# A change to a kernel

A Trainium2 kernel in Tile for eight cores. Each change is traced through the code before it is run; then its result is given, and at the end why.

## The inputs

From the reference program:

~~~python
kernel_name = 'mk_adaln_d1_jaxref_r8_d33931'
~~~

The reference program's inputs, by name, type and shape, before any split over the cores:

~~~text
L0_attn_x: bfloat16 [2, 1024, 256]
L0_attn_weight_qkv: bfloat16 [3072, 256]
L0_attn_weight_proj: bfloat16 [256, 2048]
L0_ffn_SU_ug: bfloat16 [256]
L0_ffn_SU_dp: bfloat16 [1024]
L0_ffn_Wscale_ug: bfloat16 [2048]
L0_ffn_Wscale_dp: bfloat16 [256]
L0_ffn_W_up: bfloat16 [1024, 256]
L0_ffn_W_gate: bfloat16 [1024, 256]
L0_ffn_W_down: bfloat16 [256, 1024]
L0_c: bfloat16 [2, 256]
L0_wmod: bfloat16 [256, 1536]
~~~

## The kernel

This version passes the check below. Lines that stand in the diff are not repeated here, as marked.

~~~python
# ... lines 1 to 3 stand in the diff
from concourse import mybir
BF = mybir.dt.bfloat16
F32 = mybir.dt.float32
# ... lines 7 to 19 stand in the diff
        "L0_ffn_W_gate": (all8, None),
        "L0_ffn_W_down": (all8, None),
    }
def _hadamard(n):
    h = np.ones((1, 1), np.float32)
    while h.shape[0] < n:
# ... lines 26 to 32 stand in the diff
    sel = np.zeros((128, 4, 128), np.float32)
    for r in range(8):
# ... lines 35 to 368 stand in the diff
~~~

## The check

Each version is built for the chip and then run in the instruction-level simulator with its race detector on. The run must end, and the outputs must be finite and agree with the reference within bounds. A version can fail by a data race, a semaphore race, a deadlock, NaN or inf, wrong values, a read of memory that it has not written, or a refusal by the build. The simulator fills memory that was never written with NaN and refuses most reads of bytes that still belong to an earlier tile. Tile gives a tile its slot at its first write; tiles of one tag take their slots in the order in which the code first writes them, while other ready work may be reordered; a deadlock over slots is found when the kernel is built. The race detector takes semaphore waits and drains, with what follows from them, as order. Queue order serves between TensorE's matmuls and transposes, except in the row-tile case below; on another engine it does not order a compute instruction's write after an earlier compute instruction's read, whatever the distance. It also counts as data races, when nothing orders them, two engines on one PSUM bank and 32-partition quadrant, reads included; two matmuls from different row tiles of one tiling mode into one bank and quadrant; and two Pool instructions in which different Q7 cores both read or both write the same 16 partitions, the cores being counted from each operand's start partition. A wait on an engine's compute instruction covers its earlier compute instructions. Most reads of SBUF or PSUM bytes last written under another tensor's name are refused, padding included.

## Change 1, to the kernel above

~~~diff
--- before.py
+++ after.py
@@ -1,3 +1,4 @@
+import contextlib
 import numpy as np
 import ml_dtypes
 import concourse.bass as bass
@@ -7,13 +8,13 @@
 ALU = mybir.AluOpType
 ACTF = mybir.ActivationFunctionType
 G8 = [list(range(8))]
-D = 128
 SCALE = 1.0 / float(np.sqrt(128.0))
 def input_shard_spec():
     all8 = ("core_a", "core_b", "hbm")
     grp = ("core_b", "hbm")
     return {
         "L0_attn_x": ("core_a", None, None),
+        "L0_c": ("core_a", None),
         "L0_attn_weight_qkv": (grp, None),
         "L0_attn_weight_proj": (None, grp),
         "L0_ffn_W_up": (all8, None),
@@ -26,7 +27,6 @@
         h = np.block([[h, h], [h, -h]])
     return h
 def _consts():
-    ident = np.eye(128, dtype=np.float32)
     had = _hadamard(128)
     k = np.arange(128)
     mask = np.where(k[None, :] >= k[:, None], 3.0e38, 0.0).astype(np.float32)
@@ -35,334 +35,426 @@
         for p in range(16):
             for blk in range(4):
                 sel[r * 16 + p, blk, (r // 4) * 64 + blk * 16 + p] = 1.0
-    return np.concatenate([ident, had, -had, mask, sel.reshape(128, 512)], axis=1).astype(ml_dtypes.bfloat16)
+    return np.concatenate([mask, had, -had, sel.reshape(128, 512)], axis=1).astype(ml_dtypes.bfloat16)
 def kernel(tc, ins, outs):
     nc = tc.nc
-    x = ins["L0_attn_x"]
     out = outs[0]
+    iddram = nc.inline_tensor(np.eye(128, dtype=np.float32).astype(ml_dtypes.bfloat16), name="kident")
     cdram = nc.inline_tensor(_consts(), name="kconsts")
-    import contextlib
-    es = contextlib.ExitStack()
-    with es:
+    with contextlib.ExitStack() as es:
         cp = es.enter_context(tc.tile_pool(name="const", bufs=1))
         wk = es.enter_context(tc.tile_pool(name="work", bufs=2))
         pp = es.enter_context(tc.tile_pool(name="pp", bufs=4))
-        psS = es.enter_context(tc.psum_pool(name="psS", bufs=2))
-        psO = es.enter_context(tc.psum_pool(name="psO", bufs=1))
+        psS = es.enter_context(tc.psum_pool(name="psS", bufs=3))
+        psO = es.enter_context(tc.psum_pool(name="psO", bufs=3))
         psM = es.enter_context(tc.psum_pool(name="psM", bufs=2))
-        def smallps(name="m"):
-            return psM.tile([128, 512], F32, name=name, tag="m")
+        es.enter_context(tc.manual_schedule())
+        def mps(name="m", dt=F32, w=512):
+            return psM.tile([128, w], dt, name=name, tag="m")
+        def sps(name="s", dt=F32, w=512):
+            return psS.tile([128, w], dt, name=name, tag="s")
+        def ops(name="o", dt=F32, w=258):
+            return psO.tile([128, w], dt, name=name, tag="o")
         xt = cp.tile([128, 8, 256], BF, name="xt")
-        xr = x[0].rearrange("(t p) f -> p t f", p=128)
-        for j in range(4):
-            nc.sync.dma_start(out=xt[:, 2 * j:2 * j + 2, :], in_=xr[:, 2 * j:2 * j + 2, :])
-        kc = cp.tile([128, 1024], BF, name="kc")
-        nc.scalar.dma_start(out=kc[:], in_=cdram[:, :])
-        ident = kc[:, 0:128]
+        xr = ins["L0_attn_x"][0].rearrange("(t p) f -> p t f", p=128)
+        cc2 = cp.tile([128, 2], BF, name="cc2")
+        ident = cp.tile([128, 128], BF, name="ident")
+        wm = cp.tile([128, 2, 1536], BF, name="wm")
+        wmr = ins["L0_wmod"].rearrange("(t p) f -> p t f", p=128)
+        wq = cp.tile([128, 6, 256], BF, name="wq")
+        kc = cp.tile([128, 896], BF, name="kc")
+        mask = kc[:, 0:128]
         had = kc[:, 128:256]
         nhad = kc[:, 256:384]
-        mask = kc[:, 384:512]
-        sel = kc[:, 512:1024].rearrange("p (b t) -> p b t", b=4)
-        wq = cp.tile([128, 6, 256], BF, name="wq")
-        nc.scalar.dma_start(out=wq[:], in_=ins["L0_attn_weight_qkv"].rearrange("(t p) f -> p t f", p=128))
-        wm = cp.tile([128, 2, 1536], BF, name="wm")
-        wmr = ins["L0_wmod"].rearrange("(t p) f -> p t f", p=128)
-        pid = nc.gpsimd.partition_id()
-        rows = cp.tile([24, 128], BF, name="rows")
-        cr = ins["L0_c"]
-        nc.gpsimd.dma_start(out=rows[0:4, :], in_=cr.rearrange("b (t f) -> (b t) f", f=128))
-        bsel = pid // 4
-        crr = cr.rearrange("b (t f) -> (b t) f", f=128)
-        nc.gpsimd.dma_start(out=rows[4:6, :], in_=crr[bass.ds(bsel * 2, 2), :])
-        nc.gpsimd.dma_start(out=wm[:, :, 0:512], in_=wmr[:, :, 0:512])
-        ws = ins["L0_ffn_Wscale_ug"].rearrange("(t f) -> t f", f=128)
-        nc.gpsimd.dma_start(out=rows[6:7, :], in_=ws[bass.ds(pid, 1), :])
-        nc.gpsimd.dma_start(out=rows[7:8, :], in_=ws[bass.ds(pid + 8, 1), :])
-        nc.sync.dma_start(out=rows[8:16, :], in_=ins["L0_ffn_SU_dp"].rearrange("(t f) -> t f", f=128))
-        nc.sync.dma_start(out=rows[16:18, :], in_=ins["L0_ffn_SU_ug"].rearrange("(t f) -> t f", f=128))
-        nc.sync.dma_start(out=rows[18:20, :], in_=ins["L0_ffn_Wscale_dp"].rearrange("(t f) -> t f", f=128))
-        nc.gpsimd.dma_start(out=wm[:, :, 512:1536], in_=wmr[:, :, 512:1536])
+        sel = kc[:, 384:896].rearrange("p (b t) -> p b t", b=4)
+        rows = cp.tile([14, 128], BF, name="rows")
         wug = cp.tile([128, 2, 256], BF, name="wug")
+        wdn = cp.tile([32, 1024], BF, name="wdn")
+        wp = cp.tile([128, 2, 512], BF, name="wp")
+        nc.sync.dma_start(out=xt[:, 0:2, :], in_=xr[:, 0:2, :])
+        nc.sync.dma_start(out=cc2[:], in_=ins["L0_c"][0].rearrange("(t p) -> p t", p=128))
+        nc.sync.dma_start(out=wm[:, :, 0:512], in_=wmr[:, :, 0:512])
+        nc.sync.dma_start(out=ident[:], in_=iddram[:, :])
+        nc.sync.dma_start(out=xt[:, 2:4, :], in_=xr[:, 2:4, :])
+        nc.sync.dma_start(out=wq[:], in_=ins["L0_attn_weight_qkv"].rearrange("(t p) f -> p t f", p=128))
+        nc.sync.dma_start(out=xt[:, 4:8, :], in_=xr[:, 4:8, :])
+        nc.sync.dma_start(out=kc[:], in_=cdram[:, :])
+        nc.sync.dma_start(out=wm[:, :, 512:1536], in_=wmr[:, :, 512:1536])
+        nc.sync.dma_start(out=rows[0:8, :], in_=ins["L0_ffn_SU_dp"].rearrange("(t f) -> t f", f=128))
+        nc.sync.dma_start(out=rows[8:10, :], in_=ins["L0_ffn_SU_ug"].rearrange("(t f) -> t f", f=128))
+        nc.sync.dma_start(out=rows[10:12, :], in_=ins["L0_ffn_Wscale_dp"].rearrange("(t f) -> t f", f=128))
+        pid = nc.sync.partition_id()
+        ws = ins["L0_ffn_Wscale_ug"].rearrange("(u t f) -> u t f", u=2, f=128)
+        nc.sync.dma_start(out=rows[12:14, :], in_=ws[:, bass.ds(pid, 1), :].rearrange("u t f -> (u t) f"))
+        nc.sync.dma_start(out=wp[:], in_=ins["L0_attn_weight_proj"].rearrange("(t p) f -> p t f", p=128))
         nc.sync.dma_start(out=wug[:, 0, :], in_=ins["L0_ffn_W_up"][:, :])
         nc.sync.dma_start(out=wug[:, 1, :], in_=ins["L0_ffn_W_gate"][:, :])
-        wdn = cp.tile([32, 1024], BF, name="wdn")
         nc.sync.dma_start(out=wdn[:], in_=ins["L0_ffn_W_down"][:, :])
-        wp = cp.tile([128, 2, 512], BF, name="wp")
-        nc.sync.dma_start(out=wp[:], in_=ins["L0_attn_weight_proj"].rearrange("(t p) f -> p t f", p=128))
-        nhalf = cp.tile([128, 8], F32, name="nhalf")
-        nc.gpsimd.memset(nhalf[:], -0.5)
-        ones = cp.tile([128, 128], BF, name="ones")
-        nc.vector.memset(ones[:], 1.0)
+        wrm = cp.tile([128, 512], BF, name="wrm")
+        nc.vector.memset(wrm[:], 0.0)
+        tl = cp.tile([128, 1], F32, name="tl")
+        nc.scalar.activation(tl[:], wrm[:, 0:1], ACTF.Tanh)
         vS = cp.tile([128, 8, 130], BF, name="vS")
         nc.vector.memset(vS[:, :, 128:130], 1.0)
-        ps = psM.tile([128, 512], BF, name="rt", tag="m")
-        nc.tensor.transpose(ps[:, 0:20], rows[0:20, :], kc[0:20, 0:20])
-        vec = cp.tile([128, 20], F32, name="vec")
-        nc.vector.tensor_copy(vec[:], ps[:, 0:20])
-        th = cp.tile([128, 6], F32, name="th")
-        nc.scalar.activation(th[:], vec[:, 0:6], ACTF.Tanh, scale=0.5)
-        sc1 = cp.tile([128, 6], F32, name="sc1")
-        nc.vector.scalar_tensor_tensor(sc1[:], th[:], 1.0, vec[:, 0:6], ALU.add, ALU.mult)
-        scT = cp.tile([128, 2, 3], BF, name="scT")
-        nc.vector.tensor_scalar(scT[:].rearrange("p t b -> p b t"), sc1[:].rearrange("p (b t) -> p b t", t=2), 0.5, None, ALU.mult)
-        scB = cp.tile([128, 2, 2, 64], BF, name="scB")
-        nc.gpsimd.tensor_copy(scB[:], scT[:, :, 0:2].unsqueeze(3).broadcast_to([128, 2, 2, 64]))
-        modT = cp.tile([128, 10, 3], F32, name="modT")
-        for part, blks in ((0, range(0, 4)), (1, range(4, 10))):
-            ps = smallps()
-            for n, o in enumerate(blks):
-                for t in range(2):
-                    nc.tensor.matmul(ps[:, 3 * n:3 * n + 3], lhsT=wm[:, t, o * 128:o * 128 + 128], rhs=scT[:, t, :], start=(t == 0), stop=(t == 1))
-            n = len(blks)
-            o0 = blks[0]
-            nc.vector.tensor_copy(modT[:, o0:o0 + n, :], ps[:, 0:3 * n].rearrange("p (o b) -> p o b", b=3))
-            if part == 0:
-                g1a = cp.tile([128, 2], F32, name="g1a")
-                nc.vector.tensor_scalar(g1a[:], modT[:, 2:4, 2], 1.0, None, ALU.add)
-        wqT = cp.tile([128, 2, 768], BF, name="wqT")
-        for t in range(2):
-            ps = psS.tile([128, 1024], BF, name="wt", tag="s")
-            for m in range(6):
-                nc.tensor.transpose(ps[:, m * 128:m * 128 + 128], wq[:, m, t * 128:t * 128 + 128], ident)
-            if t == 0:
-                nc.scalar.copy(wqT[:, t, :], ps[:, 0:768])
-            else:
-                nc.vector.tensor_copy(wqT[:, t, :], ps[:, 0:768])
+        def warm(n, w=512):
+            ps = mps("warm")
+            for _ in range(n):
+                nc.tensor.matmul(ps[:, 0:w], lhsT=wrm[:, 0:128], rhs=wrm[:, 0:w], start=True, stop=True)
+        warm(10)
         stats = cp.tile([128, 8, 6], F32, name="stats")
         mv = cp.tile([128, 8, 2], F32, name="mv")
         rstd = cp.tile([128, 8], F32, name="rstd")
-        ve = cp.tile([128, 8], F32, name="ve")
+        nmr = cp.tile([128, 8], F32, name="nmr")
         xn = cp.tile([128, 8, 256], BF, name="xn")
         hT = cp.tile([128, 2, 1024], BF, name="hT")
         qT = cp.tile([128, 8, 4, 128], BF, name="qT")
         kT = cp.tile([128, 1024], BF, name="kT")
-        def ln_pair(j):
+        wqT = cp.tile([128, 2, 768], BF, name="wqT")
+        modT = cp.tile([128, 12], F32, name="modT")
+        g1a = cp.tile([128, 2], F32, name="g1a")
+        def ln_stats(j):
             for t in (2 * j, 2 * j + 1):
                 nc.vector.bn_stats(stats[:, t, :], xt[:, t, :])
+            for t in (2 * j, 2 * j + 1):
                 nc.vector.bn_aggr(mv[:, t, :], stats[:, t, :])
             s = slice(2 * j, 2 * j + 2)
-            nc.vector.tensor_scalar(ve[:, s], mv[:, s, 1], 1e-5, None, ALU.add)
-            nc.gpsimd.tensor_tensor(rstd[:, s], ve[:, s], nhalf[:, s], ALU.pow)
-            for t in (2 * j, 2 * j + 1):
-                nc.vector.tensor_scalar(xn[:, t, :], xt[:, t, :], mv[:, t, 0:1], rstd[:, t:t + 1], ALU.subtract, ALU.mult)
-            ps = psM.tile([128, 2, 256], BF, name="xT", tag="m")
-            for f in range(2):
-                for u in range(2):
-                    nc.tensor.transpose(ps[:, f, u * 128:u * 128 + 128], xn[:, 2 * j + u, f * 128:f * 128 + 128], ident)
-            for f in range(2):
-                dst = hT[:, f, j * 256:j * 256 + 256]
-                if f == 0:
-                    nc.scalar.activation(dst, ps[:, f, :], ACTF.Identity, scale=g1a[:, f:f + 1], bias=modT[:, f, 2:3])
-                else:
-                    nc.vector.tensor_scalar(dst, ps[:, f, :], g1a[:, f:f + 1], modT[:, f, 2:3], ALU.mult, ALU.add)
-        def qkv_half(hf):
+            nc.gpsimd.tensor_scalar(rstd[:, s], mv[:, s, 1], 1e-5, -0.5, ALU.add, ALU.pow)
+        def ln_norm(j):
+            t0, t1 = 2 * j, 2 * j + 1
+            nc.vector.scalar_tensor_tensor(nmr[:, t1:t1 + 1], mv[:, t1, 0:1], -1.0, rstd[:, t1:t1 + 1], ALU.mult, ALU.mult)
+            nc.scalar.activation(xn[:, t1, :], xt[:, t1, :], ACTF.Identity, scale=rstd[:, t1:t1 + 1], bias=nmr[:, t1:t1 + 1])
+            nc.vector.tensor_scalar(xn[:, t0, :], xt[:, t0, :], mv[:, t0, 0:1], rstd[:, t0:t0 + 1], ALU.subtract, ALU.mult)
+        def ln_transpose(j):
+            ps = mps("xT", BF)
+            for u in range(2):
+                for f in range(2):
+                    nc.tensor.transpose(ps[:, f * 256 + u * 128:f * 256 + u * 128 + 128], xn[:, 2 * j + u, f * 128:f * 128 + 128], ident[:])
+            nc.scalar.activation(hT[:, 0, j * 256:j * 256 + 256], ps[:, 0:256], ACTF.Identity, scale=g1a[:, 0:1], bias=modT[:, 0:1])
+            nc.vector.tensor_scalar(hT[:, 1, j * 256:j * 256 + 256], ps[:, 256:512], g1a[:, 1:2], modT[:, 1:2], ALU.mult, ALU.add)
+        def k_half(hf):
             tok = slice(hf * 512, hf * 512 + 512)
-            ps = psS.tile([128, 1024], F32, name="kv", tag="s")
+            ps = sps("k")
             for t in range(2):
-                nc.tensor.matmul(ps[:, 0:512], lhsT=wqT[:, t, 512:640], rhs=hT[:, t, tok], start=(t == 0), stop=(t == 1))
+                nc.tensor.matmul(ps[:], lhsT=wqT[:, t, 512:640], rhs=hT[:, t, tok], start=(t == 0), stop=(t == 1))
+            nc.vector.tensor_copy(kT[:, tok], ps[:])
+        def q_half(hf, h):
+            tok = slice(hf * 512, hf * 512 + 512)
+            ps = sps("q")
+            for t in range(2):
+                nc.tensor.matmul(ps[:], lhsT=wqT[:, t, h * 128:h * 128 + 128], rhs=hT[:, t, tok], start=(t == 0), stop=(t == 1))
+            dst = qT[:, 4 * hf:4 * hf + 4, h, :]
+            src = ps[:].rearrange("p (b q) -> p b q", b=4)
+            if h % 2 == 0:
+                nc.scalar.copy(dst, src)
+            else:
+                nc.vector.tensor_copy(dst, src)
+        def v_half(hf):
+            ps = sps("v")
             for m in range(4):
                 for t in range(2):
-                    nc.tensor.matmul(ps[:, 512 + m * 128:640 + m * 128], lhsT=hT[:, t, hf * 512 + m * 128:hf * 512 + m * 128 + 128], rhs=wqT[:, t, 640:768], start=(t == 0), stop=(t == 1))
-            nc.vector.tensor_copy(kT[:, tok], ps[:, 0:512])
-            nc.scalar.copy(vS[:, 4 * hf:4 * hf + 4, 0:128], ps[:, 512:1024].rearrange("p (m d) -> p m d", m=4))
-            for pr in range(2):
-                ps = psS.tile([128, 1024], F32, name="q", tag="s")
-                for h in range(2):
-                    for t in range(2):
-                        hh = 2 * pr + h
-                        nc.tensor.matmul(ps[:, h * 512:h * 512 + 512], lhsT=wqT[:, t, hh * 128:hh * 128 + 128], rhs=hT[:, t, tok], start=(t == 0), stop=(t == 1))
-                dst = qT[:, 4 * hf:4 * hf + 4, 2 * pr:2 * pr + 2, :].rearrange("p b h q -> p h b q")
-                src = ps[:].rearrange("p (h b q) -> p h b q", h=2, b=4)
-                if pr == 0:
-                    nc.scalar.copy(dst, src)
-                else:
-                    nc.vector.tensor_copy(dst, src)
-        for j in range(2):
-            ln_pair(j)
-        qkv_half(0)
-        for j in range(2, 4):
-            ln_pair(j)
-        qkv_half(1)
-        dg = cp.tile([128, 2, 128], BF, name="dg")
-        for u in range(2):
-            nc.vector.tensor_scalar(dg[:, u, :], ident, vec[:, 6 + u:7 + u], None, ALU.mult)
-        ps = smallps()
+                    nc.tensor.matmul(ps[:, m * 128:m * 128 + 128], lhsT=hT[:, t, hf * 512 + m * 128:hf * 512 + m * 128 + 128], rhs=wqT[:, t, 640:768], start=(t == 0), stop=(t == 1))
+            nc.scalar.copy(vS[:, 4 * hf:4 * hf + 4, 0:128], ps[:].rearrange("p (m d) -> p m d", m=4))
+        ln_stats(0)
+        ch = cp.tile([128, 2], F32, name="ch")
+        nc.vector.tensor_scalar(ch[:], cc2[:], 0.5, None, ALU.mult)
+        th = cp.tile([128, 2], F32, name="th")
+        nc.scalar.activation(th[:], cc2[:], ACTF.Tanh, scale=0.5)
+        scT = cp.tile([128, 2], BF, name="scT")
+        nc.vector.scalar_tensor_tensor(scT[:], th[:], 1.0, ch[:], ALU.add, ALU.mult)
+        ps = mps("mod1")
+        for o in range(4):
+            for t in range(2):
+                nc.tensor.matmul(ps[:, o:o + 1], lhsT=wm[:, t, o * 128:o * 128 + 128], rhs=scT[:, t:t + 1], start=(t == 0), stop=(t == 1))
+        ln_norm(0)
+        ln_stats(1)
+        nc.vector.tensor_scalar(g1a[:], ps[:, 2:4], 1.0, None, ALU.add)
+        nc.vector.tensor_copy(modT[:, 0:4], ps[:, 0:4])
+        ln_transpose(0)
+        ln_norm(1)
         for t in range(2):
-            for u in range(2):
-                nc.tensor.matmul(ps[:, t * 256 + u * 128:t * 256 + u * 128 + 128], lhsT=wug[:, u, t * 128:t * 128 + 128], rhs=dg[:, u, :], start=True, stop=True)
-        wt1 = cp.tile([128, 2, 256], BF, name="wt1")
-        nc.scalar.copy(wt1[:], ps[:].rearrange("p (t f) -> p t f", t=2))
-        pay = cp.tile([128, 768], BF, name="pay")
-        ps = smallps()
-        for a in range(2):
-            for t in range(2):
-                nc.tensor.matmul(ps[:, a * 256:a * 256 + 256], lhsT=(nhad if a == 1 and t == 1 else had), rhs=wt1[:, t, :], start=(t == 0), stop=(t == 1))
-        for a in range(2):
-            nc.vector.tensor_scalar(pay[:, a * 256:a * 256 + 256], ps[:, a * 256:a * 256 + 256], vec[:, 16 + a:17 + a], 1.0 / 16.0, ALU.mult, ALU.mult)
-        ps = psM.tile([128, 256], BF, name="wdt", tag="m")
-        for b in range(8):
-            nc.tensor.transpose(ps[:, b * 32:b * 32 + 32], wdn[:, b * 128:b * 128 + 128], kc[0:32, 0:32])
-        wd1 = cp.tile([128, 256], BF, name="wd1")
-        nc.scalar.copy(wd1[:], ps[:])
-        ps = smallps()
-        nc.tensor.matmul(ps[:, 0:256], lhsT=had, rhs=wd1[:], start=True, stop=True)
-        bt = [cp.tile([128, 8, 32], F32, name="bt%d" % s) for s in range(4)]
-        nc.scalar.mul(bt[0][:].rearrange("p b o -> p (b o)"), ps[:, 0:256], 1.0 / 64.0)
-        for s in range(3):
-            src = bt[s][:].rearrange("p (a c d) o -> p c a (d o)", c=2, d=1 << s)
-            dst = bt[s + 1][:].rearrange("p (a c d) o -> p c a (d o)", c=2, d=1 << s)
-            nc.vector.tensor_add(dst[:, 0], src[:, 0], src[:, 1])
-            nc.vector.tensor_sub(dst[:, 1], src[:, 0], src[:, 1])
-        nc.vector.tensor_tensor(pay[:, 512:768].rearrange("p (b o) -> p b o", b=8), bt[3][:], vec[:, 8:16].unsqueeze(2).broadcast_to([128, 8, 32]), ALU.mult)
-        wall = cp.tile([128, 8, 768], BF, name="wall")
-        with tc.collective(replica_groups=G8, shared_outs=[wall[:]], sems=1) as cc:
-            (recv,) = cc.sems
-            inc = cc.remote_dma_broadcast_einops(wall[:], pay[:], remote_sem=recv, repeat="R p f -> S p R f")
-            cc.wait_inc(recv, inc, acquire=[wall[:]])
+            ps = ops("wt", BF, 768)
+            for m in range(6):
+                nc.tensor.transpose(ps[:, m * 128:m * 128 + 128], wq[:, m, t * 128:t * 128 + 128], ident[:])
+            if t == 0:
+                nc.scalar.copy(wqT[:, t, :], ps[:])
+            else:
+                nc.vector.tensor_copy(wqT[:, t, :], ps[:])
+        ln_transpose(1)
+        ln_stats(2)
+        k_half(0)
+        q_half(0, 0)
+        q_half(0, 1)
+        ln_norm(2)
+        ln_stats(3)
+        q_half(0, 2)
+        q_half(0, 3)
+        ln_transpose(2)
+        ln_norm(3)
+        v_half(0)
+        vec = cp.tile([128, 14], F32, name="vec")
+        def t_vec():
+            ps = mps("vt", BF, 16)
+            nc.tensor.transpose(ps[:, 0:14], rows[:], ident[0:14, 0:14])
+            nc.vector.tensor_copy(vec[:], ps[:, 0:14])
         def clamp_gate(dst, src, tmp):
             nc.vector.tensor_scalar(tmp, src, 0.0, 2.0, ALU.is_ge, ALU.mult)
             nc.vector.tensor_scalar(tmp, tmp, -1.0, None, ALU.add)
             nc.vector.tensor_tensor(dst, src, tmp, ALU.mult)
             nc.vector.scalar_tensor_tensor(dst, dst, 0.25, tmp, ALU.max, ALU.mult)
-        ga = cp.tile([128, 2], F32, name="ga")
-        gt = cp.tile([128, 2], F32, name="gt")
-        clamp_gate(ga[:], modT[:, 4:6, 2], gt[:])
+        gate = cp.tile([128, 12], F32, name="gate")
+        gtmp = cp.tile([128, 12], F32, name="gtmp")
         dga = cp.tile([128, 2, 128], BF, name="dga")
-        for t in range(2):
-            nc.vector.tensor_scalar(dga[:, t, :], ident, ga[:, t:t + 1], None, ALU.mult)
+        pay = cp.tile([128, 784], BF, name="pay")
+        payx = pay[:, 768:776].bitcast(F32)
+        def t_mod():
+            ps = mps("mod2")
+            for o in range(4, 12):
+                for t in range(2):
+                    nc.tensor.matmul(ps[:, o:o + 1], lhsT=wm[:, t, o * 128:o * 128 + 128], rhs=scT[:, t:t + 1], start=(t == 0), stop=(t == 1))
+            nc.vector.tensor_copy(modT[:, 4:12], ps[:, 4:12])
+            clamp_gate(gate[:, 4:12], modT[:, 4:12], gtmp[:, 4:12])
+            for t in range(2):
+                nc.vector.tensor_scalar(dga[:, t, :], ident[:], gate[:, 4 + t:5 + t], None, ALU.mult)
+        def t_payx():
+            nc.vector.tensor_scalar(payx[:, 0:2], modT[:, 8:10], 1.0, None, ALU.add)
+            nc.vector.tensor_copy(payx[:, 2:4], modT[:, 6:8])
+            gw = wk.tile([128, 2], F32, name="gw")
+            nc.vector.tensor_mul(gw[:], gate[:, 10:12], vec[:, 10:12])
+            nc.vector.tensor_copy(pay[:, 776:778], gw[:])
+            nc.vector.tensor_tensor(pay[:, 778:780], gw[:], pay[:, 776:778], ALU.subtract)
         wpT = cp.tile([128, 4, 256], BF, name="wpT")
-        for pr in range(2):
-            ps = smallps()
+        def t_wp(pr):
+            ps = mps("wpt")
             for h in range(2):
                 for t in range(2):
                     nc.tensor.matmul(ps[:, h * 256 + t * 128:h * 256 + t * 128 + 128], lhsT=wp[:, t, (2 * pr + h) * 128:(2 * pr + h) * 128 + 128], rhs=dga[:, t, :], start=True, stop=True)
-            nc.scalar.copy(wpT[:, 2 * pr:2 * pr + 2, :], ps[:].rearrange("p (h f) -> p h f", h=2))
-        g1b = cp.tile([128, 2, 2], F32, name="g1b")
-        nc.vector.tensor_scalar(g1b[:], modT[:, 8:10, 0:2], 1.0, None, ALU.add)
-        dws = cp.tile([128, 2, 128], BF, name="dws")
-        for t in range(2):
-            nc.vector.tensor_scalar(dws[:, t, :], ident, vec[:, 18 + t:19 + t], None, ALU.mult)
-        ps = smallps()
-        for t in range(2):
-            nc.tensor.matmul(ps[:, 0:256], lhsT=scB[:, t].rearrange("p b q -> p (b q)"), rhs=wm[:, t, 1280:1536], start=(t == 0), stop=(t == 1))
-        for t in range(2):
-            nc.tensor.matmul(ps[:, 256 + t * 128:384 + t * 128], lhsT=ones[:], rhs=dws[:, t, :], start=True, stop=True)
-        gb0 = cp.tile([128, 512], F32, name="gb0")
-        nc.scalar.copy(gb0[:], ps[:])
+            nc.vector.tensor_copy(wpT[:, 2 * pr:2 * pr + 2, :], ps[:].rearrange("p (h f) -> p h f", h=2))
+        dg = cp.tile([128, 2, 128], BF, name="dg")
+        wt1 = cp.tile([128, 2, 256], BF, name="wt1")
+        wd1 = cp.tile([128, 256], BF, name="wd1")
+        bt = [cp.tile([128, 8, 32], F32, name="bt%d" % s) for s in range(4)]
+        wall = cp.tile([128, 8, 784], BF, name="wall")
+        def t_dg():
+            for u in range(2):
+                nc.vector.tensor_scalar(dg[:, u, :], ident[:], vec[:, 12 + u:13 + u], None, ALU.mult)
+        def t_wt1():
+            ps = mps("wt1p")
+            for t in range(2):
+                for u in range(2):
+                    nc.tensor.matmul(ps[:, t * 256 + u * 128:t * 256 + u * 128 + 128], lhsT=wug[:, u, t * 128:t * 128 + 128], rhs=dg[:, u, :], start=True, stop=True)
+            nc.vector.tensor_copy(wt1[:], ps[:].rearrange("p (t f) -> p t f", t=2))
+        def t_wdt():
+            ps = mps("wdt", BF, 256)
+            for b in range(8):
+                nc.tensor.transpose(ps[:, b * 32:b * 32 + 32], wdn[:, b * 128:b * 128 + 128], ident[0:32, 0:32])
+            nc.vector.tensor_copy(wd1[:], ps[:])
+        def t_wh():
+            ps = mps("wh")
+            for a in range(2):
+                for t in range(2):
+                    nc.tensor.matmul(ps[:, a * 256:a * 256 + 256], lhsT=(nhad if a == 1 and t == 1 else had), rhs=wt1[:, t, :], start=(t == 0), stop=(t == 1))
+            for a in range(2):
+                nc.vector.tensor_scalar(pay[:, a * 256:a * 256 + 256], ps[:, a * 256:a * 256 + 256], vec[:, 8 + a:9 + a], 1.0 / 16.0, ALU.mult, ALU.mult)
+        def t_wdh():
+            ps = mps("wdh", F32, 256)
+            nc.tensor.matmul(ps[:], lhsT=had, rhs=wd1[:], start=True, stop=True)
+            nc.vector.tensor_scalar(bt[0][:].rearrange("p b o -> p (b o)"), ps[:], 1.0 / 64.0, None, ALU.mult)
+            for s in range(3):
+                src = bt[s][:].rearrange("p (a c d) o -> p c a (d o)", c=2, d=1 << s)
+                dst = bt[s + 1][:].rearrange("p (a c d) o -> p c a (d o)", c=2, d=1 << s)
+                nc.gpsimd.tensor_tensor(dst[:, 0], src[:, 0], src[:, 1], ALU.add)
+                nc.gpsimd.tensor_tensor(dst[:, 1], src[:, 0], src[:, 1], ALU.subtract)
+            nc.gpsimd.tensor_tensor(pay[:, 512:768].rearrange("p (b o) -> p b o", b=8), bt[3][:], vec[:, 0:8].unsqueeze(2).broadcast_to([128, 8, 32]), ALU.mult)
+        def exch(dst, src, **pat):
+            with tc.collective(replica_groups=G8, shared_outs=[dst], sems=1) as cc:
+                (recv,) = cc.sems
+                inc = cc.remote_dma_broadcast_einops(dst, src, remote_sem=recv, **pat)
+                cc.wait_inc(recv, inc, acquire=[dst])
+        def t_wgather():
+            exch(wall[:], pay[:], repeat="R p f -> S p R f")
         GB = cp.tile([128, 256], F32, name="GB")
-        gbt = cp.tile([128, 256], F32, name="gbt")
-        clamp_gate(GB[:], gb0[:, 0:256], gbt[:])
-        nc.vector.tensor_mul(GB[:], GB[:], gb0[:, 256:512])
-        lsum = cp.tile([128, 8, 4], F32, name="lsum")
-        def attn_block(i, part, slot):
-            o = psO.tile([128, 2, 512], F32, name="o", tag="o")
-            n = i + 1
-            pairs = [(k, min(k + 2, n)) for k in range(0, n, 2)]
-            for k0, k1 in pairs:
-                s = psS.tile([128, 1024], F32, name="s", tag="s")
-                for k in range(k0, k1):
-                    nc.tensor.matmul(s[:, (k - k0) * 512:(k - k0) * 512 + 512], lhsT=kT[:, k * 128:k * 128 + 128], rhs=qT[:, i].rearrange("p h q -> p (h q)"), start=True, stop=True)
-                w = (k1 - k0) * 512
-                p = pp.tile([128, 1024], BF, name="p", tag="p")
-                nc.scalar.activation(p[:, 0:w], s[:, 0:w], ACTF.Exp, scale=SCALE)
-                if k1 == n:
-                    dsl = p[:, w - 512:w].rearrange("p (h q) -> p h q", h=4)
-                    nc.vector.tensor_tensor(dsl, dsl, mask.unsqueeze(1).broadcast_to([128, 4, 128]), ALU.min)
-                for k in range(k0, k1):
-                    for h in range(4):
-                        nc.tensor.matmul(o[:, h // 2, (h % 2) * 129:(h % 2) * 129 + 129], lhsT=p[:, (k - k0) * 512 + h * 128:(k - k0) * 512 + h * 128 + 128], rhs=vS[:, k, 0:129], start=(k == 0 and h % 2 == 0), stop=(k == n - 1 and h % 2 == 1), skip_group_check=True)
-            ov = o[:, :, 0:258].rearrange("p j (h d) -> p j h d", h=2)
-            nc.vector.tensor_copy(lsum[:, i].rearrange("p (j h) -> p j h", j=2), ov[:, :, :, 128])
-            rl = wk.tile([128, 4], F32, name="rl", tag="rl")
-            nc.vector.reciprocal(rl[:], lsum[:, i])
-            on = wk.tile([128, 4, 128], BF, name="on", tag="on")
-            for j in range(2):
-                nc.vector.tensor_tensor(on[:, 2 * j:2 * j + 2, :], ov[:, j, :, 0:128], rl[:, 2 * j:2 * j + 2].unsqueeze(2).broadcast_to([128, 2, 128]), ALU.mult)
-            pt = psM.tile([128, 4, 128], BF, name="oT", tag="m")
+        gcol = cp.tile([128, 2, 4, 64], BF, name="gcol")
+        def t_gcol():
+            for b in range(2):
+                nc.gpsimd.tensor_copy(gcol[:, b], wall[:, 4 * b, 776:780].unsqueeze(2).broadcast_to([128, 4, 64]))
+        def t_GB():
+            ps = mps("gb", F32, 256)
+            for b in range(2):
+                for t in range(2):
+                    for hl in range(2):
+                        nc.tensor.matmul(ps[64 * b:64 * b + 64, t * 128:t * 128 + 128], lhsT=gcol[:, b, 2 * hl + t, :], rhs=ident[:], start=(hl == 0), stop=(hl == 1))
+            nc.scalar.copy(GB[:], ps[:])
+        rl = cp.tile([128, 8, 4], F32, name="rl")
+        part = [cp.tile([128, 4, 256], BF, name="part%d" % c) for c in range(2)]
+        rec = [cp.tile([128, 1024], BF, name="rec%d" % c) for c in range(2)]
+        order = [3, 0, 1, 2, 4, 5, 6, 7]
+        units = []
+        for i in order:
+            ks = [i] + list(range(i))
+            for n, k in enumerate(ks):
+                units.append((i, k, n == 0, n == len(ks) - 1))
+        P = {}
+        O = {}
+        def emit_qk(u):
+            i, k, first, last = units[u]
+            s = sps()
+            nc.tensor.matmul(s[:], lhsT=kT[:, k * 128:k * 128 + 128], rhs=qT[:, i].rearrange("p h q -> p (h q)"), start=True, stop=True)
+            p = pp.tile([128, 4, 128], BF, name="p", tag="p")
+            nc.scalar.activation(p[:].rearrange("p h q -> p (h q)"), s[:], ACTF.Exp, scale=SCALE)
+            if k == i:
+                nc.vector.tensor_tensor(p[:], p[:], mask.unsqueeze(1).broadcast_to([128, 4, 128]), ALU.min)
+            P[u] = p
+        def emit_pv(u):
+            i, k, first, last = units[u]
+            if first:
+                O[i] = [ops(), ops()]
+            p = P.pop(u)
             for h in range(4):
-                nc.tensor.transpose(pt[:, h, :], on[:, h, :], ident)
+                o = O[i][h // 2]
+                nc.tensor.matmul(o[:, (h % 2) * 129:(h % 2) * 129 + 129], lhsT=p[:, h, :], rhs=vS[:, k, 0:129], start=(first and h % 2 == 0), stop=(last and h % 2 == 1), skip_group_check=True)
+            if last:
+                on = wk.tile([128, 4, 128], BF, name="on", tag="on")
+                for j in range(2):
+                    ov = O[i][j][:].rearrange("p (h d) -> p h d", h=2)
+                    nc.vector.reciprocal(rl[:, i, 2 * j:2 * j + 2], ov[:, :, 128])
+                    nc.vector.tensor_tensor(on[:, 2 * j:2 * j + 2, :], ov[:, :, 0:128], rl[:, i, 2 * j:2 * j + 2].unsqueeze(2).broadcast_to([128, 2, 128]), ALU.mult)
+                return on
+        def emit_tr(i, on):
+            pt = mps("oT", BF)
+            for h in range(4):
+                nc.tensor.transpose(pt[:, h * 128:h * 128 + 128], on[:, h, :], ident[:])
             ot = wk.tile([128, 4, 128], BF, name="ot", tag="ot")
-            nc.vector.tensor_copy(ot[:], pt[:])
-            pj = smallps("pj")
+            nc.scalar.copy(ot[:].rearrange("p h q -> p (h q)"), pt[:])
+            return ot
+        def emit_proj(i, ot):
+            pj = mps("pj", F32, 256)
             for h in range(4):
-                nc.tensor.matmul(pj[:, 0:256], lhsT=ot[:, h, :], rhs=wpT[:, h, :], start=(h == 0), stop=(h == 3))
-            nc.vector.scalar_tensor_tensor(part[:, slot, :], xt[:, i, :], 0.25, pj[:, 0:256], ALU.mult, ALU.add)
-        def exchange(part, recvt):
-            with tc.collective(replica_groups=G8, shared_outs=[recvt[:]], sems=1) as cc:
-                (recv,) = cc.sems
-                inc = cc.remote_dma_broadcast_einops(recvt[:], part[:].rearrange("p b f -> p (b f)"), remote_sem=recv, rearrange="R (S p) f -> S (R p) f")
-                cc.wait_inc(recv, inc, acquire=[recvt[:]])
-        def ffn(recvt, c):
-            px = smallps("x1")
-            rv = recvt[:].rearrange("p (b f) -> p b f", b=4)
-            for b in range(4):
-                nc.tensor.matmul(px[:, 0:256], lhsT=sel[:, b, :], rhs=rv[:, b, :], start=(b == 0), stop=(b == 3))
-            x1 = wk.tile([128, 256], F32, name="x1", tag="x1")
-            nc.scalar.copy(x1[:], px[:, 0:256])
-            st = wk.tile([128, 6], F32, name="st", tag="st")
-            m2 = wk.tile([128, 2], F32, name="m2", tag="m2")
-            nc.vector.bn_stats(st[:], px[:, 0:256])
-            nc.vector.bn_aggr(m2[:], st[:])
-            v2 = wk.tile([128, 2], F32, name="v2", tag="v2")
-            nc.vector.tensor_scalar(v2[:, 0:1], m2[:, 1:2], 1e-5, None, ALU.add)
-            nc.gpsimd.tensor_tensor(v2[:, 1:2], v2[:, 0:1], nhalf[:, 0:1], ALU.pow)
-            xn2 = wk.tile([128, 256], BF, name="xn2", tag="xn2")
-            nc.vector.tensor_scalar(xn2[:], px[:, 0:256], m2[:, 0:1], v2[:, 1:2], ALU.subtract, ALU.mult)
-            pt = psM.tile([128, 2, 128], BF, name="x2T", tag="m")
-            for t in range(2):
-                nc.tensor.transpose(pt[:, t, :], xn2[:, t * 128:t * 128 + 128], ident)
-            h2 = wk.tile([128, 2, 128], BF, name="h2", tag="h2")
-            for t in range(2):
-                for b in range(2):
-                    nc.vector.tensor_scalar(h2[:, t, b * 64:b * 64 + 64], pt[:, t, b * 64:b * 64 + 64], g1b[:, t, b:b + 1], modT[:, 6 + t, b:b + 1], ALU.mult, ALU.add)
-            gT = wk.tile([128, 8, 128], BF, name="gT", tag="gT")
-            for hf in range(2):
-                pg = smallps("pg")
-                pu = smallps("pu")
-                for r in range(4):
-                    R = hf * 4 + r
-                    for t in range(2):
-                        nc.tensor.matmul(pg[:, r * 128:r * 128 + 128], lhsT=wall[:, R, t * 256 + 128:t * 256 + 256], rhs=h2[:, t, :], start=(t == 0), stop=(t == 1))
-                for r in range(4):
-                    R = hf * 4 + r
-                    for t in range(2):
-                        nc.tensor.matmul(pu[:, r * 128:r * 128 + 128], lhsT=wall[:, R, t * 256:t * 256 + 128], rhs=h2[:, t, :], start=(t == 0), stop=(t == 1))
+                nc.tensor.matmul(pj[:], lhsT=ot[:, h, :], rhs=wpT[:, h, :], start=(h == 0), stop=(h == 3))
+            nc.vector.scalar_tensor_tensor(part[i // 4][:, i % 4, :], xt[:, i, :], 0.25, pj[:], ALU.mult, ALU.add)
+        class Ffn:
+            def __init__(self, c):
+                self.c = c
+            def sel(self):
+                px = mps("x1", F32, 256)
+                rv = rec[self.c][:].rearrange("p (b f) -> p b f", b=4)
+                for b in range(4):
+                    nc.tensor.matmul(px[:], lhsT=sel[:, b, :], rhs=rv[:, b, :], start=(b == 0), stop=(b == 3))
+                st = wk.tile([128, 6], F32, name="st", tag="st")
+                m2 = wk.tile([128, 3], F32, name="m2", tag="m2")
+                nc.vector.bn_stats(st[:], px[:])
+                nc.vector.bn_aggr(m2[:, 0:2], st[:])
+                nc.gpsimd.tensor_scalar(m2[:, 2:3], m2[:, 1:2], 1e-5, -0.5, ALU.add, ALU.pow)
+                self.x1 = wk.tile([128, 256], F32, name="x1", tag="x1")
+                nc.scalar.copy(self.x1[:], px[:])
+                self.xn2 = wk.tile([128, 256], BF, name="xn2", tag="xn2")
+                nc.vector.tensor_scalar(self.xn2[:], self.x1[:], m2[:, 0:1], m2[:, 2:3], ALU.subtract, ALU.mult)
+            def tr(self):
+                pt = mps("x2T", BF, 256)
+                for t in range(2):
+                    nc.tensor.transpose(pt[:, t * 128:t * 128 + 128], self.xn2[:, t * 128:t * 128 + 128], ident[:])
+                self.h2 = wk.tile([128, 2, 128], BF, name="h2", tag="h2")
+                for t in range(2):
+                    for b in range(2):
+                        wx = wall[:, 4 * b, 768:776].bitcast(F32)
+                        src = pt[:, t * 128 + b * 64:t * 128 + b * 64 + 64]
+                        dst = self.h2[:, t, b * 64:b * 64 + 64]
+                        if t == 0:
+                            nc.scalar.activation(dst, src, ACTF.Identity, scale=wx[:, t:t + 1], bias=wx[:, 2 + t:3 + t])
+                        else:
+                            nc.vector.tensor_scalar(dst, src, wx[:, t:t + 1], wx[:, 2 + t:3 + t], ALU.mult, ALU.add)
+                self.gT = wk.tile([128, 8, 128], BF, name="gT", tag="gT")
+            def ug(self, hf):
+                pg = sps("pg")
+                pu = sps("pu")
+                for dst, off in ((pg, 128), (pu, 0)):
+                    for r in range(4):
+                        R = hf * 4 + r
+                        for t in range(2):
+                            nc.tensor.matmul(dst[:, r * 128:r * 128 + 128], lhsT=wall[:, R, t * 256 + off:t * 256 + off + 128], rhs=self.h2[:, t, :], start=(t == 0), stop=(t == 1))
                 tg = wk.tile([128, 512], F32, name="tg", tag="tg")
                 nc.scalar.activation(tg[:], pg[:], ACTF.Tanh, scale=0.5)
                 sg = wk.tile([128, 512], F32, name="sg", tag="sg")
                 nc.vector.scalar_tensor_tensor(sg[:], tg[:], 1.0, pg[:], ALU.add, ALU.mult)
-                nc.vector.tensor_tensor(gT[:, hf * 4:hf * 4 + 4, :].rearrange("p r q -> p (r q)"), sg[:], pu[:], ALU.mult)
-            py = smallps("py")
-            for k in range(8):
-                nc.tensor.matmul(py[:, 0:256].rearrange("p (r o) -> p r o", r=8), lhsT=gT[:, k, :], rhs=wall[:, :, 512 + k * 32:544 + k * 32], start=(k == 0), stop=(k == 7))
-            y1 = wk.tile([128, 256], F32, name="y1", tag="y1")
-            nc.vector.tensor_tensor(y1[:], py[:, 0:256], GB[:], ALU.mult)
-            yo = wk.tile([128, 256], BF, name="yo", tag="yo")
-            nc.vector.tensor_tensor(yo[:], y1[:], x1[:], ALU.add)
-            return yo
-        def gather_out(yo, c):
-            ev = cp.tile([128, 8, 256], BF, name="ev%d" % c)
-            with tc.collective(replica_groups=G8, shared_outs=[ev[:]], sems=1) as cc:
-                (recv,) = cc.sems
-                inc = cc.remote_dma_broadcast_einops(ev[:], yo[:], remote_sem=recv, repeat="R p f -> S p R f")
-                cc.wait_inc(recv, inc, acquire=[ev[:]])
-            for b in range(2):
-                for blk in range(4):
-                    t0 = (4 * (1 - c) + blk) * 128
-                    dst = out[b, t0:t0 + 128, :].rearrange("(r p) f -> p r f", r=8)
-                    eng = nc.sync if blk % 2 == 0 else nc.scalar
-                    eng.dma_start(out=dst, in_=ev[b * 64 + blk * 16:b * 64 + blk * 16 + 16])
-        partA = cp.tile([128, 4, 256], BF, name="partA")
-        partB = cp.tile([128, 4, 256], BF, name="partB")
-        recA = cp.tile([128, 1024], BF, name="recA")
-        recB = cp.tile([128, 1024], BF, name="recB")
-        for i in range(4, 8):
-            attn_block(i, partA, i - 4)
-        exchange(partA, recA)
-        for i in range(0, 4):
-            attn_block(i, partB, i)
-        exchange(partB, recB)
-        yA = ffn(recA, 0)
-        gather_out(yA, 0)
-        yB = ffn(recB, 1)
-        gather_out(yB, 1)
+                nc.vector.tensor_tensor(self.gT[:, hf * 4:hf * 4 + 4, :].rearrange("p r q -> p (r q)"), sg[:], pu[:], ALU.mult)
+            def down(self):
+                py = mps("py", F32, 256)
+                for k in range(8):
+                    nc.tensor.matmul(py[:].rearrange("p (r o) -> p r o", r=8), lhsT=self.gT[:, k, :], rhs=wall[:, :, 512 + k * 32:544 + k * 32], start=(k == 0), stop=(k == 7))
+                y1 = wk.tile([128, 256], F32, name="y1", tag="y1")
+                nc.vector.tensor_tensor(y1[:], py[:], GB[:], ALU.mult)
+                self.yo = wk.tile([128, 256], BF, name="yo", tag="yo")
+                nc.vector.tensor_tensor(self.yo[:], y1[:], self.x1[:], ALU.add)
+            def gather(self):
+                c = self.c
+                ev = cp.tile([128, 8, 256], BF, name="ev%d" % c)
+                exch(ev[:], self.yo[:], repeat="R p f -> S p R f")
+                for b in range(2):
+                    dst = out[b, c * 512:c * 512 + 512, :].rearrange("(q r) f -> q r f", r=8)
+                    eng = nc.sync if b == 0 else nc.scalar
+                    eng.dma_start(out=dst, in_=ev[b * 64:b * 64 + 64])
+        fa, fb = Ffn(0), Ffn(1)
+        nu = len(units)
+        todo = {u: [] for u in range(nu + 12)}
+        def at(u, f):
+            todo[u].append(f)
+        at(0, lambda: ln_transpose(3))
+        at(0, t_vec)
+        at(1, lambda: k_half(1))
+        at(1, t_mod)
+        at(2, lambda: q_half(1, 0))
+        at(3, lambda: q_half(1, 1))
+        at(3, lambda: t_wp(0))
+        at(4, lambda: t_wp(1))
+        at(4, lambda: q_half(1, 2))
+        at(5, lambda: q_half(1, 3))
+        at(6, lambda: v_half(1))
+        at(7, t_dg)
+        at(9, t_wt1)
+        at(10, t_wdt)
+        at(12, t_wh)
+        at(13, t_wdh)
+        at(13, t_payx)
+        UA = 9 + 5
+        at(UA + 2, t_wgather)
+        at(26, fa.sel)
+        at(29, t_gcol)
+        at(31, t_GB)
+        at(33, fa.tr)
+        emit_qk(0)
+        emit_qk(1)
+        for u in range(nu):
+            if u + 2 < nu:
+                emit_qk(u + 2)
+            on = emit_pv(u)
+            if on is not None:
+                i = units[u][0]
+                cell = {}
+                def f_tr(i=i, on=on, cell=cell):
+                    cell["ot"] = emit_tr(i, on)
+                def f_pj(i=i, cell=cell):
+                    emit_proj(i, cell["ot"])
+                if u < nu - 1:
+                    at(u + 3, f_tr)
+                    at(u + 5, f_pj)
+                    if u == 9:
+                        at(u + 5, lambda: exch(rec[0][:], part[0][:].rearrange("p b f -> p (b f)"), rearrange="R (p S) f -> S (R p) f"))
+                else:
+                    last = (f_tr, f_pj)
+            for f in todo[u]:
+                f()
+        for u in range(nu, nu + 12):
+            for f in todo[u]:
+                f()
+        fa.ug(0)
+        last[0]()
+        fa.ug(1)
+        last[1]()
+        exch(rec[1][:], part[1][:].rearrange("p b f -> p (b f)"), rearrange="R (p S) f -> S (R p) f")
+        fa.down()
+        fb.sel()
+        fa.gather()
+        fb.tr()
+        fb.ug(0)
+        fb.ug(1)
+        fb.down()
+        fb.gather()
~~~

### Trace

1. Hunks in order.
 - Imports, with `D` dropped. `input_shard_spec` now shards `L0_c` by core_a.
 - `_consts` becomes mask, had, -had, sel: 3*128+512 = 896 columns. `ident` has its own DRAM tensor.
 - Pools: `psS` 3, `psO` 3, `psM` 2, plus `tc.manual_schedule()`.
 - Loads move to `nc.sync`, with `rows` at 14 rows. LN, qkv and modulation handle one batch.
 - `pay` and `wall` grow from 768 to 784 columns. The exchange uses `(p S)`, and the output uses `(q r)`.
 - Attention runs as 36 units with a `todo` table. `Ffn` is a class.

2. PSUM space. `sps` at [128,512] F32 is 2048 bytes, one bank. `ops` at 258 F32 is 1032 bytes, and its `wt` use is 768 bf16 = 1536 bytes. `mps` is at most 2048 bytes. The sum 3+3+2 = 8 fills the eight banks exactly and fits.

3. Constants. `mask = kc[:, 0:128]`, `had` at 128, `nhad` at 256 and `sel` at 384:896 match the concatenation. `ident[0:14, 0:14]` and `ident[0:32, 0:32]` are written by the `iddram` load. `D` and `ones` have no remaining use in the printed body.

4. Modulation. `scT` is (tanh(c/2)+1)*(c/2), which is silu. `mod1` writes columns 0:4, and `g1a` reads 2:4. `mod2` writes 4:12. Each column opens with `start=(t == 0)` and closes before the next opens, so clearing the bank's bits harms no open sum. `payx` holds 1+scale from 8:10 and shift from 6:8, and `tr` reads them as `wx[:, t]` and `wx[:, 2+t]`. Byte offset 1536 is a multiple of 4, so the F32 view is aligned. Cores 0 and 4 stand for the two batches, in line with `r // 4` in `sel`.

5. Unit numbering. Order [3,0,1,2,4,5,6,7] gives block 3 u0-3, block 0 u4, block 1 u5-6, block 2 u7-9, block 4 u10-14, block 5 u15-20, block 6 u21-27 and block 7 u28-35, so nu = 36. The first pass emits qk(0), qk(1), qk(2), then pv(0). At u=8, qk(10) needs `qT` of block 4, which `q_half(1, 3)` finished at u=5. At u=33 qk(35) is the last, and u=34 and 35 emit none. Three `p` tiles are live against 4 buffers.

6. Could `O[i]` starve three `psO` slots? Block 3 holds two. Block 0 at u=4 takes the third, then the first again once the u=3 reciprocal and multiply have read it. Those reads stand earlier in the code, so nothing circles.

7. Does tag `on` with two buffers jam? Blocks 3, 0 and 1 write `on` at u=3, 4 and 6, while block 3's `emit_tr` sits in `todo[6]`, after `emit_pv(6)`. The third `on` therefore asks for a slot before the first one's transposes appear in the code. VectorE waits there. On TensorE, pv(6), the `v_half(1)` matmuls and the transposes follow. `v_half(1)` takes the score bank that exp(7) frees, and `oT` takes the bank of `t_wp(0)`, copied earlier. None needs VectorE work after the blocked write, so the engines form no cycle. Only a rule that placed every instruction in one global order would make a deadlock, and what `manual_schedule` does is not printed. `ot` is safe: its third write in `todo[9]` follows the projection at u=8.

8. Accumulation in `o`. `start=(first and h % 2 == 0)` clears the bank at h=0. At h=1 the bits of columns 129:258 are clear, so it overwrites. The Trainium skill's PSUM page states this overwrite and requires disjoint columns, which these are. In `t_GB`, b selects partitions 0-63 or 64-127, so the clears stay in separate quadrants, and t=0 closes before t=1 opens.

9. Is the token mapping consistent? `R (p S) f` sends partition 8p+S to core S at row 16R+p. `sel` maps it to (R//4)*64+blk*16+p. The output row q = blk*16+p with r=S gives token 8q+r = blk*128+8p+S. Slot `part[i // 4]` goes with `c*512`. The first exchange in `todo[14]` follows block 2's projection, appended just before it; the others ran at 8, 9 and 11. Indices agree.

10. Banks read by two engines: `px` by VectorE and ScalarE, `xT`, `x2T` and `pg` likewise. These are single tiles, and Tile serializes different engines on one bank within a tensor. Pool operands all start at partition 0.

11. Who writes all the bytes sent by `exch(wall[:], pay[:], ...)`? `pay = cp.tile([128, 784], BF, name="pay")`. `t_wh` writes 0:256 and 256:512, and `t_wdh` writes 512:768. `t_payx` writes 768:772 and 772:776 through the F32 view, then `pay[:, 776:778]` and `pay[:, 778:780]`. The last written column is 779. No memset, DMA or other line writes 780:784.

12. Columns 780:784 are 8 bytes on each of 128 partitions. The broadcast source is `pay[:]`, so all 784 columns are read, on every core. `pay` is alone in a one-buffer pool under its own name, so those bytes come from no earlier tile. They hold the NaN fill.

13. Does the NaN reach arithmetic? `ug` reads `wall` up to 512, `down` up to 768, `tr` 768:776 and `t_gcol` 776:780. None touches 780:784, so the output values would stay finite. The copy itself is still a read of unwritten memory, which the check names as a failure in its own right. The old `pay` had 768 columns, all written, so the gap is new.

14. Other loads. `cc2` reads `(t p) -> p t` in two-byte elements; the Trainium skill's DMA page says a strided last dimension lowers to one descriptor per element. `ws[:, bass.ds(pid, 1), :]` picks rows pid and pid+8 with the register on the issuing engine.

15. Forecast. The unwritten tail of `pay` is met on every schedule, at the weight broadcast around u=16, and ranks first. The `on` slot order is only possible, under an unseen rule. If the simulator lets a DMA carry NaN bytes that nobody consumes, the version would pass, since indices, banks and values all agree. As the check is worded, a read of memory never written is expected.

Verdict before the run: it reads memory that it has not written, or goes out of bounds (chance of passing: 45 in 100).

### Result

The version was refused by the build.

~~~text
AssertionError: tensor_scalar on nc.gpsimd: op0=add and op1=pow must each be one of bypass, add, subtract, mult, max, min, is_equal, is_gt, is_ge, is_le, is_lt, the Pool engine's TENSOR_SCALAR op set (neuron-cc: NCC_IXCG966 "Instruction engine check failed (Pool)"; a bit-vector op pair is a Vector-engine-only form there, NCC_IBIR766). not_equal and the bit-vector ops run on nc.vector.tensor_scalar; divide, pow, mod and abs_max on neither engine's tensor_scalar
~~~

## Trying a fix

The message refuses a tensor_scalar on nc.gpsimd with op0=add and op1=pow, because pow is outside the Pool engine's TENSOR_SCALAR op set. The change fused the earlier VectorE add of 1e-5 and Pool tensor_tensor pow into one such instruction, in `ln_stats` for `rstd[:, s]` and again in `Ffn.sel` for `m2[:, 2:3]`. VectorE's tensor_scalar has no pow either. One repair is to supply variance plus 1e-5 first, then raise it by the accepted tensor_tensor form with a tensor of -0.5. Both places need a repair, and this one brings back the dropped `nhalf` tile. Separately, steps 11 and 12 show that `exch(wall[:], pay[:], ...)` sends columns 780:784 unwritten, so the patch fills them once with zero.

~~~diff
--- before.py
+++ after.py
@@ -93,4 +93,6 @@
         wrm = cp.tile([128, 512], BF, name="wrm")
         nc.vector.memset(wrm[:], 0.0)
+        nhalf = cp.tile([128, 8], F32, name="nhalf")
+        nc.gpsimd.memset(nhalf[:], -0.5)
         tl = cp.tile([128, 1], F32, name="tl")
         nc.scalar.activation(tl[:], wrm[:, 0:1], ACTF.Tanh)
@@ -119,5 +121,6 @@
                 nc.vector.bn_aggr(mv[:, t, :], stats[:, t, :])
             s = slice(2 * j, 2 * j + 2)
-            nc.gpsimd.tensor_scalar(rstd[:, s], mv[:, s, 1], 1e-5, -0.5, ALU.add, ALU.pow)
+            nc.vector.tensor_scalar(rstd[:, s], mv[:, s, 1], 1e-5, None, ALU.add)
+            nc.gpsimd.tensor_tensor(rstd[:, s], rstd[:, s], nhalf[:, s], ALU.pow)
         def ln_norm(j):
             t0, t1 = 2 * j, 2 * j + 1
@@ -206,4 +209,5 @@
         dga = cp.tile([128, 2, 128], BF, name="dga")
         pay = cp.tile([128, 784], BF, name="pay")
+        nc.vector.memset(pay[:, 780:784], 0.0)
         payx = pay[:, 768:776].bitcast(F32)
         def t_mod():
@@ -344,5 +348,6 @@
                 nc.vector.bn_stats(st[:], px[:])
                 nc.vector.bn_aggr(m2[:, 0:2], st[:])
-                nc.gpsimd.tensor_scalar(m2[:, 2:3], m2[:, 1:2], 1e-5, -0.5, ALU.add, ALU.pow)
+                nc.vector.tensor_scalar(m2[:, 2:3], m2[:, 1:2], 1e-5, None, ALU.add)
+                nc.gpsimd.tensor_tensor(m2[:, 2:3], m2[:, 2:3], nhalf[:, 0:1], ALU.pow)
                 self.x1 = wk.tile([128, 256], F32, name="x1", tag="x1")
                 nc.scalar.copy(self.x1[:], px[:])
~~~

Both pow instructions take the tensor_tensor form that the passing kernel already used, and Tile orders the VectorE add before the in-place Pool write. `nhalf` adds 32 bytes per partition, and the memset makes all 784 columns of `pay` written. The main remaining risk is step 7: the third `on` is written at u=6 before the first one's transposes appear, which may be a slot deadlock under `manual_schedule`. Later lines have also not been built yet. Chance of passing: 55 in 100.

The patched version produced NaN or inf.

~~~text
concourse.bass_interp.WorkerFailure: Worker process crashed during simulation: 4 (exit code 1)
Worker 4 raised bass_rust.NonfiniteError: pay_297 has 3 nan elements, 0.0029894770408163264%
~~~

### A second try, on top of the first

The refusal of pow is gone, and the run now reaches the simulator, where a fault shows that it had hidden. Worker 4 counts 3 NaN elements in `pay_297`; 3 of 128*784 = 100352 is the printed 0.00298947 percent. Every column is now written, but `payx = pay[:, 768:776].bitcast(F32)` stores 1+scale and shift as fp32 bits in a bf16 tile. Each value's low half is arbitrary, and about one bf16 pattern in 256 is non-finite. With 128*4 = 512 low halves, about two are expected, so these are the likely three. A repair must send finite bf16 values while keeping precision: a rounded part in 768:772 and its remainder in 772:776, as `gw` already does, summed to fp32 after arrival, where `tr` now bitcasts `wall`.

~~~diff
--- before.py
+++ after.py
@@ -210,5 +210,5 @@
         pay = cp.tile([128, 784], BF, name="pay")
         nc.vector.memset(pay[:, 780:784], 0.0)
-        payx = pay[:, 768:776].bitcast(F32)
+        wxs = cp.tile([128, 2, 4], F32, name="wxs")
         def t_mod():
             ps = mps("mod2")
@@ -221,6 +221,9 @@
                 nc.vector.tensor_scalar(dga[:, t, :], ident[:], gate[:, 4 + t:5 + t], None, ALU.mult)
         def t_payx():
-            nc.vector.tensor_scalar(payx[:, 0:2], modT[:, 8:10], 1.0, None, ALU.add)
-            nc.vector.tensor_copy(payx[:, 2:4], modT[:, 6:8])
+            mx = wk.tile([128, 4], F32, name="mx")
+            nc.vector.tensor_scalar(mx[:, 0:2], modT[:, 8:10], 1.0, None, ALU.add)
+            nc.vector.tensor_copy(mx[:, 2:4], modT[:, 6:8])
+            nc.vector.tensor_copy(pay[:, 768:772], mx[:])
+            nc.vector.tensor_tensor(pay[:, 772:776], mx[:], pay[:, 768:772], ALU.subtract)
             gw = wk.tile([128, 2], F32, name="gw")
             nc.vector.tensor_mul(gw[:], gate[:, 10:12], vec[:, 10:12])
@@ -282,4 +285,5 @@
             for b in range(2):
                 nc.gpsimd.tensor_copy(gcol[:, b], wall[:, 4 * b, 776:780].unsqueeze(2).broadcast_to([128, 4, 64]))
+                nc.gpsimd.tensor_tensor(wxs[:, b, :], wall[:, 4 * b, 768:772], wall[:, 4 * b, 772:776], ALU.add)
         def t_GB():
             ps = mps("gb", F32, 256)
@@ -361,5 +365,5 @@
                 for t in range(2):
                     for b in range(2):
-                        wx = wall[:, 4 * b, 768:776].bitcast(F32)
+                        wx = wxs[:, b, :]
                         src = pt[:, t * 128 + b * 64:t * 128 + b * 64 + 64]
                         dst = self.h2[:, t, b * 64:b * 64 + 64]
~~~

All 784 columns of `pay` then hold true bf16 numbers, so the scan for NaN has no raw fp32 halves to find. `wxs` is filled in `t_gcol` at unit 29, before `fa.tr` at 33, and adds 32 bytes per partition. Two bf16 parts keep about 16 significant bits, which should stay within bounds. The remaining risk lies in later code that the run has not reached: races between Pool instructions, the exchanges and the final values. Chance of passing: 77 in 100.

The patched version passed the check.

The run confirms that the patched version builds and passes the check; it was not run on a chip. The patch removes both failures: pow runs in a Pool `tensor_tensor`, and `pay` holds finite bf16 values. Only the first is a cure in the full sense. The second try only quiets the check: the DMA copies bytes and both ends used the same F32 view, so the low halves never entered arithmetic as bf16 numbers, and the program now does the same work up to rounding. The second try's sentence that a repair must send finite bf16 values therefore holds at most for what goes through a bf16 tile under this check. It gives up the fused instruction, the direct F32 view and some low bits of 1+scale and shift. The memset of 780:784 was never tested alone.

## Why change 1 failed

The rule that decides the build is per instruction form and engine: an op that Pool accepts in `tensor_tensor` may be refused in its `tensor_scalar`. The message supplies the rule. Before the change, the split into a VectorE add and a Pool pow against `nhalf` kept the refused form out of the kernel. The first refused call traced is likely the one in `ln_stats(0)`, since the message names no site.

The second fault has its own rule: here the check judged the bytes of `pay` as bf16, in which the send reads `pay[:]`. Packing fp32 values into bf16 columns exposes their low halves as bf16 numbers, and the exponent bits of such a half may all be ones. The F32 view at the reader restores the values, but the scan of `pay` does not look through that view. The old kernel kept `g1b` and `modT` in F32 tiles on each core and sent neither through a bf16 tile, so it had no such halves.

On a chip. The build refuses this version, so no program exists and nothing reaches a chip.

The trace in hindsight. No step examined the fused line. Step 1 covered it with "LN, qkv and modulation handle one batch". Step 10, which mentions Pool operands, said "Pool operands all start at partition 0", which checks partitions and leaves the ops unchecked. That the ops were legal was assumed. The removed lines showed where to look: pow stood in a Pool `tensor_tensor` against a tensor of -0.5, at both sites.

Step 4 tested `payx` for alignment and column order, and did not ask what the fp32 halves mean when `pay` is read as bf16. The first try's run showed that.

Steps 11 to 13 count correctly: the writes to `pay` end at column 779 of 784, and all columns are sent. No run met that gap by itself, because the first try filled it together with the pow repair. Step 15 ranked it first, and its statement that the version would pass if the NaN bytes were let through is false: the build refuses it, and the fp32 halves fail the check after that. The verdict named the wrong kind of failure.

The doubt of step 7 is settled for this kernel: the order of the `on` writes stayed as it was, and the patched version built and ran to the end. The recounts in steps 2, 5 and 9 hold.

To carry over. When a change moves an op to another instruction form or another engine, check each op against the set allowed for that form on that engine; pow accepted in a Pool `tensor_tensor` is legal in the `tensor_scalar` of neither Pool nor VectorE. When fp32 values are stored through a bitcast in a bf16 tile and the tile is sent as bf16, ask also what each 2-byte half reads as, since the check may find NaN there even where the receiver restores the F32 view.
